# Semaphore bookkeeping in layer 0 and the expert block, and the allocation scope of the raw gate buffer

A Trainium2 kernel in raw Bass, reviewed for correctness before it was run.

## The reference

~~~python
import numpy as np
import jax
import jax.numpy as jnp
def _softmax(x, axis=-1):
    return jax.nn.softmax(x, axis=axis)
def _gelu(x):
    return jax.nn.gelu(x, approximate=True)
def _silu(x):
    return jax.nn.silu(x)
def _sigmoid(x):
    return jax.nn.sigmoid(x)
def _layernorm(x, axis=-1, eps=1e-05):
    m = jnp.mean(x, axis=axis, keepdims=True)
    v = jnp.var(x, axis=axis, keepdims=True)
    return (x - m) / jnp.sqrt(v + eps)
def _scatter_add(tgt, idx, src, axis=0):
    return tgt.at[idx].add(src)
def _segment_sum(src, seg, n):
    return jax.ops.segment_sum(src, seg, n)
kernel_name = 'mk_flamingo_gated_d2_seqx_r4_9e6c19'
def setup_inputs(seed: int=0):
    np.random.seed(seed)
    _w = jnp.asarray
    def _rec_inputs():
        import jax
        import jax.numpy as jnp
        _rk = jax.random.key(seed)
        x = -0.0002928 + 1 * jax.random.normal(jax.random.fold_in(_rk, 1), (4, 512, 256), jnp.float32)
        _lenS = 512 - jax.random.randint(jax.random.fold_in(_rk, 7), (4,), 0, max(1, 512 // 4) + 1, jnp.int32)
        _lenS2 = 512 - jax.random.randint(jax.random.fold_in(_rk, 8), (4,), 0, max(1, 512 // 4) + 1, jnp.int32)
        _ctx_2048P = jax.random.normal(jax.random.fold_in(_rk, 11), (4, 16, 512), jnp.float32)
        _ctx_2048c = jax.random.dirichlet(jax.random.fold_in(_rk, 511), 0.3 * jnp.ones((16,), jnp.float32), (4, 512))
        _ctx_2048t = jnp.einsum('bsk,bkd->bsd', _ctx_2048c, _ctx_2048P)
        _ctx_2048t = _ctx_2048t * jax.lax.rsqrt(jnp.mean(jnp.square(_ctx_2048t)) + 1e-12) * 0.953939
        ctx_2048 = -0.000514642 + 1.00011 * (_ctx_2048t + 0.3 * jax.random.normal(jax.random.fold_in(_rk, 611), (4, 512, 512), jnp.float32))
        _g = jax.random.normal(jax.random.fold_in(_rk, 9001), (2, 2), jnp.float32)
        _g = jnp.sign(_g) * jnp.maximum(jnp.abs(_g), 1.0) + (_g == 0) * 1.0
        g_xattn = _g[0]
        g_ffn = _g[1]
        return (x, ctx_2048, g_xattn, g_ffn)
    x, ctx_2048, g_xattn, g_ffn = _rec_inputs()
    def _L0_xattn_setup():
        import jax, jax.numpy as jnp
        import numpy as np
        NUM_HEADS = 16
        key = jax.random.key(seed)
        ks = jax.random.split(key, 5)
        dim = 256
        B, N, N_c = (4, 256, 64)
        x = jax.random.normal(ks[0], (B, N, dim), dtype=jnp.float32)
        context = jax.random.normal(ks[1], (B, N_c, 2 * dim), dtype=jnp.float32)
        w_qkv = jax.random.normal(ks[2], (3 * dim, dim), dtype=jnp.float32) * 0.02
        w_proj = jax.random.normal(ks[3], (dim, dim), dtype=jnp.float32) * 0.02
        b_proj = jax.random.normal(ks[4], (dim,), dtype=jnp.float32) * 0.02
        return {'x': x, 'context': context, 'w_qkv': w_qkv, 'w_proj': w_proj, 'b_proj': b_proj}
    _L0_xattn_all = _L0_xattn_setup()
    _L0_xattn_in = {k: v for k, v in _L0_xattn_all.items() if k in ('w_qkv', 'w_proj', 'b_proj')}
    del _L0_xattn_all
    def _L0_ffn_setup():
        import jax, jax.numpy as jnp
        import numpy as np
        D_MODEL = 256
        M = 64
        INNER = 16
        key = jax.random.key(seed)
        ks = jax.random.split(key, 9)
        def init(k, shape, fan_in):
            bound = 1.0 / np.sqrt(fan_in)
            return jax.random.uniform(k, shape, jnp.float32, -bound, bound)
        x = jax.random.normal(ks[0], (16, 1024, D_MODEL), dtype=jnp.float32)
        Win = init(ks[1], (D_MODEL, M), D_MODEL)
        bin_ = init(ks[2], (M,), D_MODEL)
        W1 = init(ks[3], (M, INNER), 1)
        b1 = init(ks[4], (M, INNER), 1)
        W2 = init(ks[5], (M, INNER), INNER)
        b2 = init(ks[6], (M,), INNER)
        Wout = init(ks[7], (M, D_MODEL), M)
        bout = init(ks[8], (D_MODEL,), M)
        return {'x': x, 'Win': Win, 'bin_': bin_, 'W1': W1, 'b1': b1, 'W2': W2, 'b2': b2, 'Wout': Wout, 'bout': bout}
    _L0_ffn_all = _L0_ffn_setup()
    _L0_ffn_in = {k: v for k, v in _L0_ffn_all.items() if k in ('Win', 'bin_', 'W1', 'b1', 'W2', 'b2', 'Wout', 'bout')}
    del _L0_ffn_all
    def _L1_xattn_setup():
        import jax, jax.numpy as jnp
        import numpy as np
        B, N, DIM = (8, 1024, 256)
        M, CTX = (64, 512)
        HEADS, DH = (16, 64)
        INNER = HEADS * DH
        EPS = 1e-06
        def _split_heads(t):
            b, n, _ = t.shape
            return t.reshape(b, n, HEADS, DH).transpose(0, 2, 1, 3)
        key = jax.random.key(seed)
        ks = jax.random.split(key, 6)
        x = jax.random.normal(ks[0], (B, N, DIM), dtype=jnp.float32)
        context = jax.random.normal(ks[1], (B, M, CTX), dtype=jnp.float32)
        Wq = jax.random.normal(ks[2], (DIM, INNER), dtype=jnp.float32) / np.sqrt(DIM)
        Wkv = jax.random.normal(ks[3], (CTX, 2 * INNER), dtype=jnp.float32) / np.sqrt(CTX)
        null_kv = jax.random.normal(ks[4], (2, DH), dtype=jnp.float32) / np.sqrt(2.0)
        Wout = jax.random.normal(ks[5], (INNER, DIM), dtype=jnp.float32) / np.sqrt(INNER)
        ln_scale = jnp.ones((DIM,), dtype=jnp.float32)
        ln_bias = jnp.zeros((DIM,), dtype=jnp.float32)
        return {'x': x, 'context': context, 'Wq': Wq, 'Wkv': Wkv, 'null_kv': null_kv, 'Wout': Wout, 'ln_scale': ln_scale, 'ln_bias': ln_bias}
    _L1_xattn_all = _L1_xattn_setup()
    _L1_xattn_in = {k: v for k, v in _L1_xattn_all.items() if k in ('Wq', 'Wkv', 'null_kv', 'Wout', 'ln_scale', 'ln_bias')}
    del _L1_xattn_all
    def _L1_ffn_setup():
        import jax, jax.numpy as jnp
        import numpy as np
        B, T, D = (1, 256, 256)
        E, S, H = (8, 2, 1024)
        key = jax.random.key(seed)
        kx, kg, k1, k2, k3 = jax.random.split(key, 5)
        X = jax.random.normal(kx, (B, T, D), jnp.float32)
        Wg = jax.random.normal(kg, (D, E), jnp.float32) * 0.02
        bg = jnp.zeros((E,), jnp.float32)
        W1 = jax.random.normal(k1, (E, D, H), jnp.float32) * 0.02
        W3 = jax.random.normal(k3, (E, D, H), jnp.float32) * 0.02
        W2 = jax.random.normal(k2, (E, H, D), jnp.float32) * 0.02
        return {'X': X, 'Wg': Wg, 'bg': bg, 'W1': W1, 'W2': W2, 'W3': W3}
    _L1_ffn_all = _L1_ffn_setup()
    _L1_ffn_in = {k: v for k, v in _L1_ffn_all.items() if k in ('Wg', 'bg', 'W1', 'W2', 'W3')}
    del _L1_ffn_all
    return {'x': x, 'ctx_2048': ctx_2048, 'g_xattn': g_xattn, 'g_ffn': g_ffn, 'L0_xattn_w_qkv': _L0_xattn_in['w_qkv'], 'L0_xattn_w_proj': _L0_xattn_in['w_proj'], 'L0_xattn_b_proj': _L0_xattn_in['b_proj'], 'L0_ffn_Win': _L0_ffn_in['Win'], 'L0_ffn_bin_': _L0_ffn_in['bin_'], 'L0_ffn_W1': _L0_ffn_in['W1'], 'L0_ffn_b1': _L0_ffn_in['b1'], 'L0_ffn_W2': _L0_ffn_in['W2'], 'L0_ffn_b2': _L0_ffn_in['b2'], 'L0_ffn_Wout': _L0_ffn_in['Wout'], 'L0_ffn_bout': _L0_ffn_in['bout'], 'L1_xattn_Wq': _L1_xattn_in['Wq'], 'L1_xattn_Wkv': _L1_xattn_in['Wkv'], 'L1_xattn_null_kv': _L1_xattn_in['null_kv'], 'L1_xattn_Wout': _L1_xattn_in['Wout'], 'L1_xattn_ln_scale': _L1_xattn_in['ln_scale'], 'L1_xattn_ln_bias': _L1_xattn_in['ln_bias'], 'L1_ffn_Wg': _L1_ffn_in['Wg'], 'L1_ffn_bg': _L1_ffn_in['bg'], 'L1_ffn_W1': _L1_ffn_in['W1'], 'L1_ffn_W2': _L1_ffn_in['W2'], 'L1_ffn_W3': _L1_ffn_in['W3']}
def reference(x, ctx_2048, g_xattn, g_ffn, L0_xattn_w_qkv, L0_xattn_w_proj, L0_xattn_b_proj, L0_ffn_Win, L0_ffn_bin_, L0_ffn_W1, L0_ffn_b1, L0_ffn_W2, L0_ffn_b2, L0_ffn_Wout, L0_ffn_bout, L1_xattn_Wq, L1_xattn_Wkv, L1_xattn_null_kv, L1_xattn_Wout, L1_xattn_ln_scale, L1_xattn_ln_bias, L1_ffn_Wg, L1_ffn_bg, L1_ffn_W1, L1_ffn_W2, L1_ffn_W3):
    import jax
    import jax.numpy as jnp
    def _L0_xattn_ref(x, context, w_qkv, w_proj, b_proj):
        import jax, jax.numpy as jnp
        import numpy as np
        NUM_HEADS = 16
        B, N, C = x.shape
        H = NUM_HEADS
        D = C // H
        scale = D ** (-0.5)
        qkv = (x @ w_qkv.T).reshape(B, N, 3, H, D).transpose(2, 0, 3, 1, 4)
        q, k, v = (qkv[0], qkv[1], qkv[2])
        N_c = context.shape[1]
        kv = context.reshape(B, N_c, 2, H, D).transpose(2, 0, 3, 1, 4)
        extra_k, extra_v = (kv[0], kv[1])
        k = jnp.concatenate([extra_k, k], axis=2)
        v = jnp.concatenate([extra_v, v], axis=2)
        dtype = q.dtype
        attn = jnp.einsum('bhnd,bhmd->bhnm', q * scale, k).astype(jnp.float32)
        attn = jax.nn.softmax(attn, axis=-1).astype(dtype)
        out = jnp.einsum('bhnm,bhmd->bhnd', attn, v)
        out = out.transpose(0, 2, 1, 3).reshape(B, N, C)
        return out @ w_proj.T + b_proj
    def _L0_ffn_ref(x, Win, bin_, W1, b1, W2, b2, Wout, bout):
        import jax, jax.numpy as jnp
        import numpy as np
        D_MODEL = 256
        M = 64
        INNER = 16
        s = jnp.einsum('btd,dm->btm', x, Win) + bin_
        h = jax.nn.relu(s[..., None] * W1 + b1)
        g = jnp.einsum('btmh,mh->btm', h, W2) + b2
        out = jnp.einsum('btm,md->btd', g, Wout) + bout
        return out
    def _L1_xattn_ref(x, context, Wq, Wkv, null_kv, Wout, ln_scale, ln_bias):
        import jax, jax.numpy as jnp
        import numpy as np
        B, N, DIM = (8, 1024, 256)
        M, CTX = (64, 512)
        HEADS, DH = (16, 64)
        INNER = HEADS * DH
        EPS = 1e-06
        def _split_heads(t):
            b, n, _ = t.shape
            return t.reshape(b, n, HEADS, DH).transpose(0, 2, 1, 3)
        scale = DH ** (-0.5)
        b = x.shape[0]
        q = _split_heads(jnp.einsum('bnd,df->bnf', x, Wq))
        kv = jnp.einsum('bmc,cf->bmf', context, Wkv)
        k, v = jnp.split(kv, 2, axis=-1)
        k, v = (_split_heads(k), _split_heads(v))
        nk = jnp.broadcast_to(null_kv[0], (b, HEADS, 1, DH))
        nv = jnp.broadcast_to(null_kv[1], (b, HEADS, 1, DH))
        k = jnp.concatenate((nk, k), axis=-2)
        v = jnp.concatenate((nv, v), axis=-2)
        q = q * scale
        sim = jnp.einsum('bhid,bhjd->bhij', q, k)
        attn = jax.nn.softmax(sim, axis=-1)
        out = jnp.einsum('bhij,bhjd->bhid', attn, v)
        out = out.transpose(0, 2, 1, 3).reshape(b, -1, INNER)
        out = jnp.einsum('bnf,fd->bnd', out, Wout)
        mu = jnp.mean(out, axis=-1, keepdims=True)
        var = jnp.var(out, axis=-1, keepdims=True)
        out = (out - mu) * jax.lax.rsqrt(var + EPS) * ln_scale + ln_bias
        return out
    def _L1_ffn_ref(X, Wg, bg, W1, W2, W3):
        import jax, jax.numpy as jnp
        import numpy as np
        B, T, D = (1, 256, 256)
        E, S, H = (8, 2, 1024)
        logits = jnp.einsum('btd,de->bte', X, Wg) + bg
        topv, topi = jax.lax.top_k(logits, S)
        w = jax.nn.softmax(topv, axis=-1)
        xs = X[:, :, None, :] * w[..., None]
        out = X
        for e in range(E):
            h = jax.nn.silu(jnp.einsum('btsd,dh->btsh', xs, W1[e])) * jnp.einsum('btsd,dh->btsh', xs, W3[e])
            y = jnp.einsum('btsh,hd->btsd', h, W2[e])
            mask = (topi == e)[..., None]
            out = out + jnp.where(mask, y, 0.0).sum(axis=2)
        return out
    x = x + jnp.tanh(g_xattn[0]) * _L0_xattn_ref(_layernorm(x, axis=-1), ctx_2048, L0_xattn_w_qkv, L0_xattn_w_proj, L0_xattn_b_proj)
    x = x + jnp.tanh(g_ffn[0]) * _L0_ffn_ref(_layernorm(x, axis=-1), L0_ffn_Win, L0_ffn_bin_, L0_ffn_W1, L0_ffn_b1, L0_ffn_W2, L0_ffn_b2, L0_ffn_Wout, L0_ffn_bout)
    x = x + jnp.tanh(g_xattn[1]) * _L1_xattn_ref(_layernorm(x, axis=-1), ctx_2048, L1_xattn_Wq, L1_xattn_Wkv, L1_xattn_null_kv, L1_xattn_Wout, L1_xattn_ln_scale, L1_xattn_ln_bias)
    x = x + jnp.tanh(g_ffn[1]) * _L1_ffn_ref(_layernorm(x, axis=-1), L1_ffn_Wg, L1_ffn_bg, L1_ffn_W1, L1_ffn_W2, L1_ffn_W3)
    return x
_drawn_inputs = setup_inputs
def setup_inputs(seed=0):
    import zlib
    import numpy as np
    out = dict(_drawn_inputs(seed))
    spreads = {'g_ffn': (-1.0, 0.2),
     'L1_xattn_ln_scale': (1.0, 0.2),
     'L1_xattn_ln_bias': (0.0, 0.1),
     'L1_ffn_bg': (0.0, 0.8)}
    factors = {'L0_xattn_w_qkv': 8.0,
     'L0_xattn_b_proj': 4.984,
     'L0_ffn_bin_': 8.0,
     'L1_xattn_null_kv': 8.0,
     'L1_ffn_Wg': 3.984,
     'L1_ffn_W1': 3.273,
     'L1_ffn_W2': 3.252,
     'L1_ffn_W3': 3.283}
    for name, (base, spread) in spreads.items():
        noise = np.random.default_rng([zlib.crc32(name.encode()), seed]).standard_normal(out[name].shape)
        drawn = base * np.exp(spread * noise) if base else spread * noise
        out[name] = jnp.asarray(drawn.astype(out[name].dtype))
    for name, factor in factors.items():
        out[name] = (out[name] * factor).astype(out[name].dtype)
    return out
~~~

## The kernel before

This version passed the check below.

Parts that the change does not touch are left out, as marked.

~~~python
from contextlib import ExitStack
import concourse.bass as bass
from concourse import mybir
F32 = mybir.dt.float32
F32R = mybir.dt.float32r
U32 = mybir.dt.uint32
ALU = mybir.AluOpType
ACT = mybir.ActivationFunctionType
AX_X = mybir.AxisListType.X
P = 128
BANK = 512
LN_EPS = 1e-5
LN_OUT_EPS = 1e-6
RSQRT_MAGIC = 0x5F3759DF
ROW_PAD = 16
class Shapes:
    def __init__(self, x, ctx, w_win, w_router, moe_w1, null_kv, wq1):
        self.B, self.N, self.D = x.shape
        self.M, self.C = ctx.shape[1], ctx.shape[2]
        self.TT = self.N // P
        self.T = self.B * self.TT
        self.DC = self.D // P
# ... lines 23 to 33 left out
class Norm:
    STEPS = 3
# ... lines 36 to 69 left out
    return last
def layer0(nc, s, g, bank, wide, dram):
    T, H, DH, N, D = s.TT, s.H, s.DH0, s.N, s.D
    ST = 64
    M_ROW = 2 * DH
    LAST = slice(M_ROW + 1, M_ROW + 1 + DH)
    SLOTS = 3
    PAIRS, QUADS = H // 2, H // 4
    KT = s.KT0
    SCALE = float(DH) ** -0.5
    PT_RING = 6
    with ExitStack() as ctx:
        def sb(name, shape, dt=F32):
            return ctx.enter_context(nc.sbuf_tensor("l0_" + name, shape, dt))
        def sem(name):
            return ctx.enter_context(nc.semaphore(name))
        w_qkv = sb("w_qkv", [P, s.DC, 3 * D])
        w_proj = sb("w_proj", [P, s.DC, D])
        b_proj = sb("b_proj", [P, D])
        w_in = sb("w_in", [P, s.DC, P])
        w_out = sb("w_out", [P, D])
        b_out = sb("b_out", [P, D])
        b_in = sb("b_in", [P, 1])
        w1 = sb("w1", [P, 8])
        b1 = sb("b1", [P, 8])
        w2 = sb("w2", [P, 8])
        b2 = sb("b2", [P, 1])
        ctx_sb = sb("ctx_sb", [P, T, 2 * D])
        xn = sb("xn", [P, T, D])
        xT = sb("xT", [P, s.DC, N])
        ffn_xn = sb("ffn_xn", [P, T, D])
        ffn_xT = sb("ffn_xT", [P, s.DC, N])
        q_stack = sb("q_stack", [P, T, H, ST])
        k_stack = sb("k_stack", [P, 2, H, ST])
        kT = sb("kT", [P, PAIRS, KT * P], F32R)
        qT = sb("qT", [P, SLOTS, 4, N], F32R)
        max_cols = sb("max_cols", [P, T, P])
        v_ones = sb("v_ones", [P, KT, H, 2 * DH])
        probs = sb("probs", [P, PT_RING, 2, N])
        pv = sb("pv", [P, N])
        o_tok = sb("o_tok", [P, T, H, DH])
        recip = sb("recip", [P, T, 4])
        oT = sb("oT", [P, s.DC, N])
        tile_max = sb("tile_max", [P, T, H, 2])
        units = sb("units", [P, 2, N])
        gated = sb("gated", [P, N])
        s_in = sb("s_in", [P, N])
        x_bias = sb("x_bias", [P, T, D])
        stats = sb("stats", [P, T, 6])
        mv = sb("mv", [P, T, 2])
        work = sb("work", [P, 4, T])
        norm = Norm(nc, T, stats, mv, work)
        norm_ffn = Norm(nc, T, sb("ffn_stats", [P, T, 6]), sb("ffn_mv", [P, T, 2]), sb("ffn_work", [P, 4, T]))
        gates_loaded = sem("gates_loaded")
        gates_ready = sem("gates_ready")
        x_loaded = [sem(f"x_loaded_{b}") for b in range(s.B)]
        biases_loaded = sem("l0_biases_loaded")
        loaded = sem("l0_weights_loaded")
        ctx_ready = sem("l0_ctx_ready")
        xn_ready = sem("l0_xn_ready")
        xT_psum = sem("l0_xT_psum")
        xT_act = sem("l0_xT_act")
        xT_dve = sem("l0_xT_dve")
        qk_psum = sem("l0_qk_psum")
        v_psum = sem("l0_v_psum")
        qk_split = sem("l0_qk_split")
        v_copied = sem("l0_v_copied")
        q_split = sem("l0_q_split")
        split = sem("l0_split")
        dup = sem("l0_dup")
        tr_psum = sem("l0_tr_psum")
        tr_act = sem("l0_tr_act")
        max_psum = sem("l0_max_psum")
        max_read = sem("l0_max_read")
        negmax = sem("l0_negmax")
        negmaxT = sem("l0_negmaxT")
        rows_act = sem("l0_rows_act")
        rows_dve = sem("l0_rows_dve")
        q_psum = sem("l0_q_psum")
        q_ready = sem("l0_q_ready")
        s_psum = sem("l0_s_psum")
        exp_done = sem("l0_exp_done")
        pv_done = sem("l0_pv_done")
        pv_copied = sem("l0_pv_copied")
        o_psum = sem("l0_o_psum")
        o_ready = sem("l0_o_ready")
        bias_added = sem("l0_bias_added")
        oT_psum = sem("l0_oT_psum")
        oT_act = sem("l0_oT_act")
        oT_dve = sem("l0_oT_dve")
        proj_psum = sem("l0_proj_psum")
        resid = sem("l0_resid")
        xn2_ready = sem("l0_xn2_ready")
        xT2_psum = sem("l0_xT2_psum")
        xT2_act = sem("l0_xT2_act")
        xT2_dve = sem("l0_xT2_dve")
        sin_psum = sem("l0_sin_psum")
        sin_ready = sem("l0_sin_ready")
        unit_ready = sem("l0_unit_ready")
        unit_used = sem("l0_unit_used")
        ffn_psum = sem("l0_ffn_psum")
        ffn_done = sem("l0_ffn_done")
        NI = s.KT0
        NCTX = s.KT0 - T
        EARLY = 2
        def tokens(b):
            return g["x"][:, b * T:(b + 1) * T, :]
        def item_banks(i):
            return 4 if i < NCTX and i % 2 == 0 else 6
        def projected(t):
            return (bank(4), bank(5)) if t % 2 == 0 else (bank(2), bank(3))
        def split_parts(src, dst, low):
            src = src.rearrange("p (h d) -> p h d", h=H)
            nc.vector.tensor_copy(dst[:, :, 0:DH].bitcast(F32R), src)
            nc.vector.drain()
            return nc.vector.tensor_tensor(dst[:, :, low], src, dst[:, :, 0:DH], ALU.subtract)
        def split_keys(src, kt):
            return split_parts(src, k_stack[:, kt % 2], slice(DH, 2 * DH))
        def split_context(dve, b, t):
            if t >= 2:
                dve.wait_ge(tr_psum, b * NI + t - 1)
            split_keys(ctx_sb[:, t, 0:D], t).then_inc(split, 1)
        def norm_tokens(dve, b):
            dve.drain()
            norm.statistics(dve, lambda t: tokens(b)[:, t, :], LN_EPS)
            for t in range(T):
                norm.apply(xn[:, t, :], tokens(b)[:, t, :], t).then_inc(xn_ready, 1)
        def copy_high(pool, b, kt):
            pool.wait_ge(split, b * (NCTX + T) + kt + 1)
            k = k_stack[:, kt % 2]
            nc.gpsimd.tensor_copy(k[:, :, LAST], k[:, :, 0:DH]).then_inc(dup, 1)
        with nc.Block() as block:
            @block.sync
            def _(sp):
                def load_tokens(b):
                    sp.dma_start(tokens(b), dram["x"][b].rearrange("(t p) n -> p t n", p=P)).then_inc(x_loaded[b], 16)
                load_tokens(0)
                sp.dma_start(ctx_sb[:], dram["ctx"][0].rearrange("(t p) n -> p t n", p=P)).then_inc(ctx_ready, 16)
                for i in range(2):
                    for j, name in enumerate(("g_xattn", "g_ffn")):
                        sp.dma_start(g["gates_raw"][:, 2 * i + j:2 * i + j + 1],
                                     dram[name][i:i + 1].partition_broadcast(P)).then_inc(gates_loaded, 16)
                sp.dma_start(b_proj[:], dram["b_proj"].partition_broadcast(P)).then_inc(biases_loaded, 16)
                sp.dma_start(b_out[:], dram["b_out"].partition_broadcast(P)).then_inc(biases_loaded, 16)
                sp.dma_start(w_qkv[:], dram["w_qkvT"].rearrange("(c p) n -> p c n", p=P)).then_inc(loaded, 16)
                sp.dma_start(w_proj[:], dram["w_projT"].rearrange("(c p) n -> p c n", p=P)).then_inc(loaded, 16)
                for half in range(2):
                    sp.dma_start(w_in[:, :, half * s.FM:(half + 1) * s.FM],
                                 dram["w_in"].rearrange("(c p) n -> p c n", p=P)).then_inc(loaded, 16)
                    rows = slice(half * s.FM, (half + 1) * s.FM)
                    sp.dma_start(w_out[rows, :], dram["w_out"]).then_inc(loaded, 16)
                    sp.dma_start(b_in[rows, :], dram["b_in"].unsqueeze(1)).then_inc(loaded, 16)
                    for dst, src in ((w1, "w1"), (b1, "b1"), (w2, "w2")):
                        sp.dma_start(dst[rows, :], dram[src][:, 8 * half:8 * half + 8]).then_inc(loaded, 16)
                sp.dma_start(b2[0:s.FM, :], dram["b2"].unsqueeze(1)).then_inc(loaded, 16)
                for b in range(1, s.B):
                    load_tokens(b)
                sp.wait_ge(loaded, 16 * 15)
                for b in range(1, s.B):
                    sp.wait_ge(x_loaded[b], 16)
            @block.scalar
            def _(act):
                act.wait_ge(gates_loaded, 64)
                nc.scalar.activation(g["gates"][:], g["gates_raw"][:], ACT.Tanh).then_inc(gates_ready, 1)
            @block.vector
            def _(dve):
                nc.vector.memset(k_stack[:], 0.0)
                dve.drain()
                nc.vector.memset(k_stack[:, :, :, M_ROW:M_ROW + 1], 1.0)
                dve.wait_ge(x_loaded[0], 16)
                norm_tokens(dve, 0)
                dve.wait_ge(ctx_ready, 16)
                for t in range(EARLY):
                    split_context(dve, 0, t)
                nc.vector.memset(q_stack[:], 0.0)
                dve.wait_ge(gates_ready, 1)
                dve.wait_ge(biases_loaded, 32)
                nc.vector.tensor_scalar(b_proj[:], b_proj[:], g["gates"][:, 0:1], None, ALU.mult)
                nc.vector.tensor_scalar(b_out[:], b_out[:], g["gates"][:, 1:2], None, ALU.mult)
            @block.gpsimd
            def _(pool):
                nc.gpsimd.memset(g["ident"][:], 0.0)
                nc.gpsimd.memset(v_ones[:], 1.0)
                nc.gpsimd.memset(qT[:].bitcast(F32), 0.0)
                nc.gpsimd.memset(max_cols[:], 0.0)
                pool.drain()
                nc.gpsimd.memset(b2[s.FM:P, :], 0.0)
                pool.drain()
                nc.gpsimd.affine_select(out=g["ident"][:], in_=g["ident"][:], compare_op=ALU.not_equal, fill=1.0,
                                        base=0, pattern=[[-1, P]], channel_multiplier=1)
                for t in range(EARLY):
                    copy_high(pool, 0, t)
        for b in range(s.B + 1):
            before, now = b >= 1, b < s.B
            with nc.Block() as block:
                @block.tensor
                def _(pe):
# ... lines 267 to 338 left out
                    if before:
                        pe.wait_ge(unit_used, b * 8)
                        for t in range(T):
                            nc.tensor.matmul(result(t), gated[:, t * P:(t + 1) * P], w_out[:],
                                             start=True, stop=True).then_inc(ffn_psum, 1)
                    if now:
                        for t in range(T):
# ... lines 346 to 349 left out
                def _(act):
# ... lines 351 to 368 left out
                    if before:
                        act.wait_ge(sin_ready, b)
                        for i in range(8):
                            if i >= 2:
                                act.wait_ge(unit_used, 8 * (b - 1) + i - 1)
                            nc.scalar.activation(units[:, i % 2, :], s_in[:], ACT.Relu, bias=b1[:, i:i + 1],
                                                 scale=w1[:, i:i + 1]).then_inc(unit_ready, 1)
                    if now:
                        for t in range(T):
# ... lines 378 to 407 left out
                def _(dve):
                    def result(t):
                        return bank(t // 2)[:, t % 2 * D:(t % 2 + 1) * D]
                    def add_result(ready, t, gate):
                        dve.wait_ge(ready, (b - 1) * T + (t // 2 + 1) * 2)
                        x_t = tokens(b - 1)[:, t, :]
# ... lines 414 to 426 left out
                    if before:
                        for t in range(T):
                            dve.wait_ge(bias_added, 2 * (b - 1) * T + t + 1)
                            add_result(proj_psum, t, g["gates"][:, 0:1]).then_inc(resid, 1)
                        dve.drain()
                        norm_ffn.statistics(dve, lambda t: tokens(b - 1)[:, t, :], LN_EPS)
                        for t in range(T):
                            norm_ffn.apply(ffn_xn[:, t, :], tokens(b - 1)[:, t, :], t).then_inc(xn2_ready, 1)
                        dve.wait_ge(xT2_psum, 2 * b)
                        nc.vector.tensor_copy(ffn_xT[:, 1, :], bank(3)).then_inc(xT2_dve, 1)
                    if now:
                        split_context(dve, b, 3)
                    if before:
                        dve.wait_ge(sin_psum, b)
                        nc.vector.tensor_scalar(s_in[:], bank(2), b_in[:, 0:1], None, ALU.add).then_inc(sin_ready, 1)
                    if now:
                        dve.wait_ge(xT_psum, 2 * b + 2)
                        nc.vector.tensor_copy(xT[:, 1, :], bank(5)).then_inc(xT_dve, 1)
                    if before:
                        for i in range(8):
                            dve.wait_ge(unit_ready, 8 * (b - 1) + i + 1)
                            if i == 0:
                                nc.vector.tensor_scalar(gated[:], units[:, 0, :], w2[:, 0:1], b2[:, 0:1], ALU.mult,
                                                        ALU.add).then_inc(unit_used, 1)
                            else:
                                dve.drain()
                                nc.vector.scalar_tensor_tensor(out=gated[:], in0=units[:, i % 2, :], scalar=w2[:, i:i + 1],
                                                               in1=gated[:], op0=ALU.mult, op1=ALU.add).then_inc(unit_used, 1)
                    if now:
                        split_projected(0)
                    if before:
                        dve.wait_ge(bias_added, 2 * b * T)
                        for t in range(T):
                            add_result(ffn_psum, t, g["gates"][:, 1:2]).then_inc(ffn_done, 1)
                    if now:
                        for t in range(1, T):
                            split_projected(t)
            if not now:
                break
            UNITS = QUADS * KT * 2
            MAXES = H * T * 2
            FIRST_BANKS = (4, 5, 0, 1, 2, 3)
            def max_bank(n):
                return FIRST_BANKS[n % len(FIRST_BANKS)] if n < 8 * T else 4 + n % 2
            COVER = 2
            STACK_AT = (3, 5)
            with nc.Block() as block:
                @block.tensor
                def _(pe):
                    def stack_queries(quad, c):
                        p = 2 * quad + c
                        if p >= 1:
                            pe.wait_ge(q_ready, b * PAIRS + p)
                        for t in range(T):
                            src = q_stack[:, t].rearrange("p h r -> p (h r)")
                            last = nc.tensor.transpose(bank(7)[:, t * P:(t + 1) * P],
                                                       src[:, p * P:(p + 1) * P], g["ident"][:])
                        last.then_inc(q_psum, 1)
                    def transpose_max(quad):
                        pe.wait_ge(negmax, b * QUADS + quad + 1)
                        pe.wait_ge(q_ready, b * PAIRS + min(2 * quad + 4, PAIRS))
                        if quad >= 2:
                            pe.wait_ge(o_ready, b * QUADS + quad - 1)
                        for t in range(T):
# ... lines 491 to 570 left out
                def _(act):
# ... lines 572 to 592 left out
                    for quad in range(QUADS):
                        for u in range(2 * KT):
# ... lines 595 to 598 left out
                            nc.scalar.activation(probs[:, n % PT_RING], wide(2 * (n % 2)), ACT.Exp,
                                                 scale=SCALE).then_inc(exp_done, 1)
                            if u % 2 and u // 2 in STACK_AT and quad + 2 < QUADS:
                                place_queries(quad + 2, STACK_AT.index(u // 2))
# ... lines 603 to 650 left out
def layer1(nc, s, g, bank, dram):
    T, H, DH, N, D = s.TT, s.H, s.DH1, s.N, s.D
    PAIRS = H // 2
    KT = s.KT1
    SCALE = float(DH) ** -0.5
    RING = 8
    UNITS = 2 * KT
    NULL_COL = DH // 2
    ident, x_resid, gates, routed = g["ident"], g["x"], g["gates"], g["routed"][:, :, 0:s.D]
    with ExitStack() as ctx:
        def sb(name, shape, dt=F32):
            return ctx.enter_context(nc.sbuf_tensor("l1_" + name, shape, dt))
        def sem(name):
            return ctx.enter_context(nc.semaphore(name))
# ... lines 665 to 737 left out
        with nc.Block() as block:
# ... lines 739 to 928 left out
            def _(act):
# ... lines 930 to 948 left out
                def null_probs(g, j):
# ... lines 950 to 952 left out
                    row = j * DH + NULL_COL
                    last = nc.scalar.activation(null_p[:, j, :], bank(2)[row:row + 1, :], ACT.Exp, scale=SCALE)
                    if j == 1:
                        last.then_inc(null_exp, 1)
# ... lines 957 to 961 left out
                for b in range(s.B):
# ... lines 963 to 970 left out
                    for p in range(PAIRS):
                        g = b * PAIRS + p
                        parts = high_parts(g + 1) if p + 1 < PAIRS else iter(())
                        for u in range(UNITS):
                            n = g * UNITS + u
                            act.wait_ge(s_psum, n + 1)
                            if n >= RING:
# ... lines 978 to 980 left out
                                act.wait_ge(summed, back_g + 1)
                            nc.scalar.activation(probs[:, n % RING, :], bank(n % 2), ACT.Exp, scale=SCALE).then_inc(exp_done, 1)
                            if u == UNITS - 2:
                                for j in range(2):
# ... lines 985 to 1026 left out
            def _(dve):
# ... lines 1028 to 1079 left out
                def prepare_biases():
                    dve.wait_ge(small_loaded, 16 * 4)
                    nc.vector.tensor_scalar(ln_scale[:], ln_scale[:], gates[:, 2:3], None, ALU.mult)
                    nc.vector.tensor_scalar(ln_bias[:], ln_bias[:], gates[:, 2:3], None, ALU.mult).then_inc(biases_ready, 1)
                    dve.wait_ge(filled, 1)
                def prepare_w_null(c):
# ... lines 1086 to 1135 left out
def experts(nc, s, g, bank, dram, out):
    T, D, E, N, B = s.T, s.D, s.E, s.N, s.B
    TB = s.TT
    NB = T // TB
    TOP = 2
    ROWS = 256
    HALVES = ROWS // P
    TILES = TOP * T * P // ROWS + E - 1
    MOST = -(-T * P // ROWS)
    FT = s.FT
    PIECE = 2
    W_SLOTS = 8
    SPLITS = 8
    AHEAD = 5
    DELAY = 2
    WIDE = D + ROW_PAD
    xs_dram = nc.dram_tensor("moe_sorted_x", [TILES * ROWS, WIDE], F32).ap()
    RESULTS = TILES * ROWS
    y_dram = nc.dram_tensor("moe_y", [RESULTS + TOP * T * P, D], F32).ap()
    with ExitStack() as ctx:
        def sb(name, shape, dt=F32):
            return ctx.enter_context(nc.sbuf_tensor("moe_" + name, shape, dt))
        def sem(name):
            return ctx.enter_context(nc.semaphore(name))
# ... lines 1160 to 1173 left out
        top = sb("top", [P, 4, T])
        weight = sb("weight", [P, TOP, T])
        sums = sb("sums", [P, 2, T + 1, E])
        full = sb("full", [P, E, MOST])
        n_tiles = sb("n_tiles", [P, 2, E + 1])
        past = sb("past", [P, TILES, E])
        tile_expert = sb("tile_expert", [P, TILES])
        expert_ids = sb("expert_ids", [P, TILES], U32)
        slot = sb("slot", [P, TOP, T])
        slot_ids = sb("slot_ids", [P, TOP, T], U32)
        first_rows = sb("first_rows", [P, T, WIDE])
        token_places = sb("token_places", [P, TOP, T], U32)
        row_places = sb("row_places", [P, TILES, HALVES], U32)
        places = sb("places", [P, 3, HALVES], U32)
        rows = (first_rows, xn)
        w13 = sb("w13", [P, W_SLOTS, 2 * s.DC, PIECE * P])
        w2 = sb("w2", [P, W_SLOTS, PIECE, D])
        stats = sb("stats", [P, TB, 6])
        mv = sb("mv", [P, TB, 2])
        work = sb("work", [P, 4, TB])
        norm = Norm(nc, TB, stats, mv, work)
        loaded = sem("moe_router_loaded")
        zeroed = sem("moe_zeroed")
        cleared = sem("moe_cleared")
        xn_ready = sem("moe_xn_ready")
        xT_psum = sem("moe_xT_psum")
        xT_act = sem("moe_xT_act")
        xT_dve = sem("moe_xT_dve")
        lg_psum = sem("moe_lg_psum")
        tops = sem("moe_tops")
        exped = sem("moe_exped")
        either_ready = sem("moe_either_ready")
        prefix_psum = sem("moe_prefix_psum")
        weights_ready = sem("moe_weights_ready")
        first_scaled = sem("moe_first_scaled")
        second_scaled = sem("moe_second_scaled")
        ids_ready = sem("moe_ids_ready")
        scattered = sem("moe_scattered")
        with ExitStack() as inner:
            xT = inner.enter_context(nc.sbuf_tensor("moe_xT", [P, s.DC, T * P], F32))
            cmp = inner.enter_context(nc.sbuf_tensor("moe_cmp", [P, T, E, E], F32))
            tie = inner.enter_context(nc.sbuf_tensor("moe_tie", [P, T, E, E], F32))
            with nc.Block() as block:
                @block.sync
                def _(sp):
                    sp.dma_start(w_router[:], dram["w_router"].rearrange("(c p) n -> p c n", p=P)).then_inc(loaded, 16)
                    sp.dma_start(b_router[:], dram["b_router"].partition_broadcast(P)).then_inc(loaded, 16)
                    sp.wait_ge(zeroed, 1)
                    sp.dma_start(xs_dram.rearrange("(n p) d -> p n d", p=P),
                                 zeros[:].unsqueeze(1).to_broadcast([P, TILES * HALVES, WIDE])).then_inc(cleared, 16)
                @block.gpsimd
                def _(pool):
                    nc.gpsimd.memset(zeros[:], 0.0).then_inc(zeroed, 1)
                    nc.gpsimd.memset(before[:], 1.0)
                    nc.gpsimd.memset(ones[:], 1.0)
                    nc.gpsimd.memset(lower[:], 1.0)
                    nc.gpsimd.iota(steps[:], pattern=[[ROWS, MOST]], base=0, channel_multiplier=0,
                                   allow_small_or_imprecise_dtypes=True)
                    nc.gpsimd.iota(token_places[:], pattern=[[T * P, TOP], [P, T]], base=RESULTS, channel_multiplier=1)
                    nc.gpsimd.iota(row_places[:], pattern=[[ROWS, TILES], [P, HALVES]], base=0, channel_multiplier=1)
                    for k in range(TOP):
                        nc.gpsimd.memset(rows[k][:, :, D:WIDE], 0.0)
                    nc.gpsimd.iota(tile_no[:], pattern=[[1, TILES]], base=0, channel_multiplier=0,
                                   allow_small_or_imprecise_dtypes=True)
                    pool.drain()
                    nc.gpsimd.affine_select(out=before[:], in_=before[:], compare_op=ALU.is_gt, fill=0.0, base=0,
                                            pattern=[[1, E], [-1, E]], channel_multiplier=0)
# ... lines 1241 to 1282 left out
            with nc.Block() as block:
                @block.vector
                def _(dve):
# ... lines 1286 to 1312 left out
                    dve.drain()
                    nc.vector.reciprocal(weight[:, 0, :], top[:, 0, :])
                    dve.drain()
                    nc.vector.tensor_tensor(weight[:, 1, :], top[:, 3, :], weight[:, 0, :],
                                            ALU.mult).then_inc(weights_ready, 1)
                    dve.wait_ge(prefix_psum, 2)
# ... lines 1319 to 1328 left out
                    nc.vector.tensor_tensor(full[:], sums[:, src, T, :].unsqueeze(2).to_broadcast([P, E, MOST]),
                                            steps[:].unsqueeze(1).to_broadcast([P, E, MOST]), ALU.is_gt)
                    nc.vector.tensor_tensor(work8[:], sums[:, src, 0:T, :],
                                            bank(0)[:, 0:T * E].rearrange("p (t e) -> p t e", t=T), ALU.add)
                    dve.drain()
                    nc.vector.memset(n_tiles[:, 0, 0:1], 0.0)
                    nc.vector.reduce_sum(n_tiles[:, 0, 1:E + 1], full[:], AX_X)
                    src, d = 0, 1
                    while d <= E:
                        dve.drain()
                        nc.vector.tensor_copy(n_tiles[:, 1 - src, 0:d], n_tiles[:, src, 0:d])
                        nc.vector.tensor_tensor(n_tiles[:, 1 - src, d:E + 1], n_tiles[:, src, d:E + 1],
                                                n_tiles[:, src, 0:E + 1 - d], ALU.add)
                        src, d = 1 - src, 2 * d
                    dve.drain()
                    nc.vector.tensor_tensor(past[:], tile_no[:].unsqueeze(2).to_broadcast([P, TILES, E]),
                                            n_tiles[:, src, 1:E + 1].unsqueeze(1).to_broadcast([P, TILES, E]), ALU.is_ge)
                    nc.vector.tensor_scalar(n_tiles[:, 1 - src, 0:E], n_tiles[:, src, 0:E], float(ROWS), None, ALU.mult)
                    dve.drain()
                    nc.vector.reduce_sum(tile_expert[:], past[:], AX_X)
                    nc.vector.tensor_tensor(work8[:], work8[:], n_tiles[:, 1 - src, 0:E].unsqueeze(1).to_broadcast([P, T, E]),
                                            ALU.add)
                    dve.drain()
                    nc.vector.tensor_scalar(expert_ids[:], tile_expert[:], float(E - 1), None, ALU.min)
                    for k in range(TOP):
                        nc.vector.tensor_tensor(chosen[:, k], chosen[:, k], work8[:], ALU.mult)
                    dve.drain()
                    for k in range(TOP):
                        nc.vector.reduce_sum(slot[:, k, :], chosen[:, k], AX_X)
                    dve.drain()
                    nc.vector.tensor_copy(slot_ids[:], slot[:]).then_inc(ids_ready, 1)
                    for t in range(T):
                        nc.vector.scalar_tensor_tensor(out=g["x"][:, t, :], in0=xn[:, t, 0:D], scalar=g["gates"][:, 3:4],
                                                       in1=g["x"][:, t, :], op0=ALU.mult, op1=ALU.add)
                @block.scalar
                def _(act):
                    act.wait_ge(tops, 1)
                    nc.scalar.activation(top[:, 3, :], top[:, 2, :], ACT.Exp).then_inc(exped, 1)
                    act.wait_ge(weights_ready, 1)
                    for t in range(T):
                        nc.scalar.activation(first_rows[:, t, 0:D], xn[:, t, 0:D], ACT.Copy,
                                             scale=weight[:, 0, t:t + 1]).then_inc(first_scaled, 1)
                @block.tensor
                def _(pe):
                    pe.wait_ge(either_ready, 1)
                    flat = either[:].rearrange("p t e -> p (t e)")
                    nc.tensor.matmul(bank(0)[:, 0:T * E], lower[:], flat, start=True, stop=True).then_inc(prefix_psum, 1)
                    nc.tensor.matmul(bank(1)[:, 0:T * E], ones[:], flat, start=True, stop=True).then_inc(prefix_psum, 1)
        w13_hi = sb("w13_hi", [P, SPLITS, 2 * s.DC, P], F32R)
        w13_lo = sb("w13_lo", [P, SPLITS, 2 * s.DC, P], F32R)
        w2_hi = sb("w2_hi", [P, SPLITS, D], F32R)
        w2_lo = sb("w2_lo", [P, SPLITS, D], F32R)
        xs = sb("xs", [P, 2, HALVES, WIDE])
        xs_hi = sb("xs_hi", [P, 2, s.DC, ROWS], F32R)
        xs_lo = sb("xs_lo", [P, 2, s.DC, ROWS], F32R)
        gate = sb("gate", [P, 3, ROWS])
        hid = sb("hid", [P, 3, ROWS])
        hid_hi = sb("hid_hi", [P, 3, ROWS], F32R)
        hid_lo = sb("hid_lo", [P, 3, ROWS], F32R)
        y_sb = sb("y_sb", [P, 2, HALVES, D])
        w_ready = [sem(f"moe_w_ready_{i}") for i in range(W_SLOTS)]
        xs_ready = [sem(f"moe_xs_ready_{i}") for i in range(2)]
        w13_rounded = sem("moe_w13_rounded")
        w2_rounded = sem("moe_w2_rounded")
        w13_split = sem("moe_w13_split")
        w2_split = sem("moe_w2_split")
        xsT_psum = sem("moe_xsT_psum")
        xs_rounded = sem("moe_xs_rounded")
        xsT_ready = sem("moe_xsT_ready")
        up_psum = sem("moe_up_psum")
        gate_done = sem("moe_gate_done")
        hid_raw = sem("moe_hid_raw")
# ... lines 1401 to 1405 left out
        STEPS = TILES * FT
        PIECES = STEPS // PIECE
        def arrived(k):
            return (k // PIECE) % W_SLOTS, slice(k % PIECE * P, (k % PIECE + 1) * P), k % PIECE
        with nc.Block() as block:
# ... lines 1411 to 1487 left out
            def _(act):
# ... lines 1489 to 1498 left out
                for t in range(T):
                    nc.scalar.activation(xn[:, t, 0:D], xn[:, t, 0:D], ACT.Copy,
                                         scale=weight[:, 1, t:t + 1]).then_inc(second_scaled, 1)
                for k in range(AHEAD):
                    round_weights(k)
# ... lines 1504 to 1559 left out
            def _(pool):
# ... lines 1561 to 1566 left out
                for k in range(TOP):
                    for t in range(T):
                        if k == 1:
                            pool.wait_ge(second_scaled, t + 1)
                        nc.gpsimd.indirect_dma_start(
                            out=xs_dram, out_offset=bass.IndirectOffsetOnAxis(ap=slot_ids[:, k, t:t + 1], axis=0),
                            in_=rows[k][:, t, :], in_offset=None).then_inc(scattered, 16)
                def store_results(i):
# ... lines 1575 to 1593 left out
        with nc.Block() as block:
# ... lines 1595 to 1602 left out
                for b in range(NB):
                    load_results(act, 1, b)
            @block.vector
            def _(dve):
                for b in range(NB):
                    dve.wait_ge(results_loaded[b], 16 * TOP)
                    nc.vector.tensor_tensor(block_rows(first_rows, b), block_rows(first_rows, b), block_rows(xn, b), ALU.add)
                    dve.drain()
                    nc.vector.scalar_tensor_tensor(out=block_rows(g["x"], b), in0=block_rows(first_rows, b),
                                                   scalar=g["gates"][:, 3:4], in1=block_rows(g["x"], b), op0=ALU.mult,
                                                   op1=ALU.add).then_inc(fin, 1)
            @block.sync
            def _(sp):
                for b in range(NB):
                    load_results(sp, 0, b)
                for b in range(NB):
                    sp.wait_ge(fin, b + 1)
                    sp.dma_start(out[b].rearrange("(t p) n -> p t n", p=P), block_rows(g["x"], b)).then_inc(stored, 16)
                sp.wait_ge(stored, 16 * NB)
def flamingo(nc, dram, out):
    s = Shapes(dram["x"], dram["ctx"], dram["w_in"], dram["w_router"], dram["moe_w1"], dram["null_kv"], dram["wq"])
    with ExitStack() as ctx:
        def sb(name, shape, dt=F32):
            return ctx.enter_context(nc.sbuf_tensor(name, shape, dt))
        psum = ctx.enter_context(nc.psum_tensor("psum", [P, 8 * BANK], F32))
        def bank(i):
            return psum[:, i * BANK:(i + 1) * BANK]
        def wide(i):
            return psum[:, i * BANK:(i + 2) * BANK]
        g = {"x": sb("x_resid", [P, s.T, s.D]), "ident": sb("ident", [P, P]), "gates": sb("gates", [P, 4])}
        gates_raw = sb("gates_raw", [P, 4])
        g["gates_raw"] = gates_raw
        layer0(nc, s, g, bank, wide, dram)
        g["routed"] = sb("routed_xn", [P, s.T, s.D + ROW_PAD])
        layer1(nc, s, g, bank, dram)
        experts(nc, s, g, bank, dram, out)
def kernel(**inputs):
    import numpy as np
    import concourse.bacc as bacc
    from concourse.bass_utils import run_bass_kernel_spmd
    a = {k: np.asarray(v) for k, v in inputs.items()}
    arrays = {
        "x": a["x"], "ctx": a["ctx_2048"], "ctxT": a["ctx_2048"].transpose(0, 2, 1),
        "g_xattn": a["g_xattn"], "g_ffn": a["g_ffn"],
        "w_qkvT": a["L0_xattn_w_qkv"].T, "w_projT": a["L0_xattn_w_proj"].T, "b_proj": a["L0_xattn_b_proj"],
        "w_in": a["L0_ffn_Win"], "b_in": a["L0_ffn_bin_"], "w1": a["L0_ffn_W1"], "b1": a["L0_ffn_b1"],
        "w2": a["L0_ffn_W2"], "b2": a["L0_ffn_b2"], "w_out": a["L0_ffn_Wout"], "b_out": a["L0_ffn_bout"],
        "wq": a["L1_xattn_Wq"], "wkv": a["L1_xattn_Wkv"], "null_kv": a["L1_xattn_null_kv"], "wo": a["L1_xattn_Wout"],
        "ln_scale": a["L1_xattn_ln_scale"], "ln_bias": a["L1_xattn_ln_bias"],
        "w_router": a["L1_ffn_Wg"], "b_router": a["L1_ffn_bg"],
        "moe_w1": a["L1_ffn_W1"], "moe_w2": a["L1_ffn_W2"], "moe_w3": a["L1_ffn_W3"],
    }
    arrays = {f"in_{k}": np.ascontiguousarray(v) for k, v in arrays.items()}
    nc = bacc.Bacc("TRN2", target_bir_lowering=False, num_devices=1)
    dram = {k[3:]: nc.dram_tensor(k, v.shape, mybir.dt.from_np(v.dtype), kind="ExternalInput").ap()
            for k, v in arrays.items()}
    out = nc.dram_tensor("out_x", a["x"].shape, F32, kind="ExternalOutput").ap()
    flamingo(nc, dram, out)
    result = run_bass_kernel_spmd(nc, [arrays], core_ids=[0])
    return result.results[0]["out_x"]
~~~

## The change

The edit tidies the kernel's resources. It drops four semaphores that only counted progress (`qk_split`, `ffn_done`, `first_scaled`, `ids_ready`), together with the increments on them, and leaves the end of each `nc.Block()` to order their producers before later readers. It also allocates the raw gate scalars inside `layer0`, their only user, so that their SBUF space is free again for layer 1 and the experts.

~~~diff
--- before.py
+++ after.py
@@ -96,8 +96,9 @@
         b2 = sb("b2", [P, 1])
         ctx_sb = sb("ctx_sb", [P, T, 2 * D])
         xn = sb("xn", [P, T, D])
         xT = sb("xT", [P, s.DC, N])
+        gates_raw = sb("gates_raw", [P, 4])
         ffn_xn = sb("ffn_xn", [P, T, D])
         ffn_xT = sb("ffn_xT", [P, s.DC, N])
         q_stack = sb("q_stack", [P, T, H, ST])
         k_stack = sb("k_stack", [P, 2, H, ST])
@@ -131,9 +132,8 @@
         xT_act = sem("l0_xT_act")
         xT_dve = sem("l0_xT_dve")
         qk_psum = sem("l0_qk_psum")
         v_psum = sem("l0_v_psum")
-        qk_split = sem("l0_qk_split")
         v_copied = sem("l0_v_copied")
         q_split = sem("l0_q_split")
         split = sem("l0_split")
         dup = sem("l0_dup")
@@ -167,9 +167,8 @@
         sin_ready = sem("l0_sin_ready")
         unit_ready = sem("l0_unit_ready")
         unit_used = sem("l0_unit_used")
         ffn_psum = sem("l0_ffn_psum")
-        ffn_done = sem("l0_ffn_done")
         NI = s.KT0
         NCTX = s.KT0 - T
         EARLY = 2
         def tokens(b):
@@ -206,9 +205,9 @@
                 load_tokens(0)
                 sp.dma_start(ctx_sb[:], dram["ctx"][0].rearrange("(t p) n -> p t n", p=P)).then_inc(ctx_ready, 16)
                 for i in range(2):
                     for j, name in enumerate(("g_xattn", "g_ffn")):
-                        sp.dma_start(g["gates_raw"][:, 2 * i + j:2 * i + j + 1],
+                        sp.dma_start(gates_raw[:, 2 * i + j:2 * i + j + 1],
                                      dram[name][i:i + 1].partition_broadcast(P)).then_inc(gates_loaded, 16)
                 sp.dma_start(b_proj[:], dram["b_proj"].partition_broadcast(P)).then_inc(biases_loaded, 16)
                 sp.dma_start(b_out[:], dram["b_out"].partition_broadcast(P)).then_inc(biases_loaded, 16)
                 sp.dma_start(w_qkv[:], dram["w_qkvT"].rearrange("(c p) n -> p c n", p=P)).then_inc(loaded, 16)
@@ -229,9 +228,9 @@
                     sp.wait_ge(x_loaded[b], 16)
             @block.scalar
             def _(act):
                 act.wait_ge(gates_loaded, 64)
-                nc.scalar.activation(g["gates"][:], g["gates_raw"][:], ACT.Tanh).then_inc(gates_ready, 1)
+                nc.scalar.activation(g["gates"][:], gates_raw[:], ACT.Tanh).then_inc(gates_ready, 1)
             @block.vector
             def _(dve):
                 nc.vector.memset(k_stack[:], 0.0)
                 dve.drain()
@@ -456,9 +455,9 @@
                         split_projected(0)
                     if before:
                         dve.wait_ge(bias_added, 2 * b * T)
                         for t in range(T):
-                            add_result(ffn_psum, t, g["gates"][:, 1:2]).then_inc(ffn_done, 1)
+                            add_result(ffn_psum, t, g["gates"][:, 1:2])
                     if now:
                         for t in range(1, T):
                             split_projected(t)
             if not now:
@@ -1204,11 +1203,9 @@
         exped = sem("moe_exped")
         either_ready = sem("moe_either_ready")
         prefix_psum = sem("moe_prefix_psum")
         weights_ready = sem("moe_weights_ready")
-        first_scaled = sem("moe_first_scaled")
         second_scaled = sem("moe_second_scaled")
-        ids_ready = sem("moe_ids_ready")
         scattered = sem("moe_scattered")
         with ExitStack() as inner:
             xT = inner.enter_context(nc.sbuf_tensor("moe_xT", [P, s.DC, T * P], F32))
             cmp = inner.enter_context(nc.sbuf_tensor("moe_cmp", [P, T, E, E], F32))
@@ -1355,9 +1352,9 @@
                     dve.drain()
                     for k in range(TOP):
                         nc.vector.reduce_sum(slot[:, k, :], chosen[:, k], AX_X)
                     dve.drain()
-                    nc.vector.tensor_copy(slot_ids[:], slot[:]).then_inc(ids_ready, 1)
+                    nc.vector.tensor_copy(slot_ids[:], slot[:])
                     for t in range(T):
                         nc.vector.scalar_tensor_tensor(out=g["x"][:, t, :], in0=xn[:, t, 0:D], scalar=g["gates"][:, 3:4],
                                                        in1=g["x"][:, t, :], op0=ALU.mult, op1=ALU.add)
                 @block.scalar
@@ -1366,9 +1363,9 @@
                     nc.scalar.activation(top[:, 3, :], top[:, 2, :], ACT.Exp).then_inc(exped, 1)
                     act.wait_ge(weights_ready, 1)
                     for t in range(T):
                         nc.scalar.activation(first_rows[:, t, 0:D], xn[:, t, 0:D], ACT.Copy,
-                                             scale=weight[:, 0, t:t + 1]).then_inc(first_scaled, 1)
+                                             scale=weight[:, 0, t:t + 1])
                 @block.tensor
                 def _(pe):
                     pe.wait_ge(either_ready, 1)
                     flat = either[:].rearrange("p t e -> p (t e)")
@@ -1629,10 +1626,8 @@
             return psum[:, i * BANK:(i + 1) * BANK]
         def wide(i):
             return psum[:, i * BANK:(i + 2) * BANK]
         g = {"x": sb("x_resid", [P, s.T, s.D]), "ident": sb("ident", [P, P]), "gates": sb("gates", [P, 4])}
-        gates_raw = sb("gates_raw", [P, 4])
-        g["gates_raw"] = gates_raw
         layer0(nc, s, g, bank, wide, dram)
         g["routed"] = sb("routed_xn", [P, s.T, s.D + ROW_PAD])
         layer1(nc, s, g, bank, dram)
         experts(nc, s, g, bank, dram, out)
~~~

## The check

The check is the build for the chip, then a run in the instruction-level simulator with its race detector on. The run must end, and the outputs must be finite and agree with the reference within bounds. The ways it can end:

A. it passes
B. a data race: two accesses to the same memory (SBUF, PSUM or DRAM) that nothing orders, a PSUM bank conflict among them
C. a semaphore race: a wait that different increments can meet, or an increment or clear that is not ordered with a wait and can change what the wait sees
D. deadlock or hang: instructions wait on each other for ever, whether the build finds the cycle, the simulator stops, or the run times out
E. NaN or inf turns up in an output or on the way
F. wrong values: finite, but they differ from the reference by more than the check allows
G. a read of memory that was never written or still holds another tile's data, or an access out of bounds
H. the build refuses the kernel: no space, an operand or instruction that the hardware rules do not allow, or a check of the builder such as low-precision accumulation
I. the chip stops the program with an error

## The review, before the run

**Least trusted: writes that lose their increment and are read by another engine later.** There are three.

1. `nc.vector.tensor_copy(slot_ids[:], slot[:])` on VectorE is read by `indirect_dma_start` on GpSimd through `ap=slot_ids[:, k, t:t + 1]`.
   - The copy lies in one `nc.Block()` and the scatter in the next.
   - The visible scatter waits only for `second_scaled`, and only when `k == 1`. The k=0 scatters therefore already relied on the end of the Block.
   - An increment that nobody waits on orders nothing, so removing it removes no edge.

2. ScalarE writes `first_rows[:, t, 0:D]` for 16 values of t. GpSimd scatters `rows[0]`, which is `first_rows`, in the following Block.
   - The old `first_scaled` count has no visible wait.
   - In contrast, the k=1 rows are scaled in the same Block as their scatter. Their `second_scaled` increment and wait are both kept.

3. `add_result(ffn_psum, t, ...)` writes `tokens(b - 1)` and reads banks 0 and 1.
   - The later users of the tokens are layer 1 and the experts, in later Blocks.
   - The first increment series, `resid`, is kept on the projection pass, where readers in the same Block need it.
   - After the FFN results, the visible VectorE code goes on to `split_projected`, which uses banks 2 and 4 via `projected(t)`.

**Does the end of a Block really order unsignalled writes?** Unchanged code that already passed depends on it.
- `affine_select` into `g["ident"]` in the first Block carries no increment, yet TensorE transposes with it later.
- The gated `b_proj` and `b_out`, and `memset(q_stack[:], 0.0)`, are not signalled either.
- `slot_ids` and `first_rows` needed the same barrier before the change.

**Hidden waits.** Omitted lines are identical in both versions. A leftover `wait_ge` on a removed name would be a NameError while building. No visible line still names any of the four. `qk_split` loses only its declaration, so no visible increment or wait used it. A wait left in place with its increments gone could not deadlock, because the name no longer exists.

**Gate buffer.**
- `gates_raw` is declared before the closures that use it.
- Four DMAs fill columns `2 * i + j` = 0 to 3, adding 4 × 16 = 64 to `gates_loaded`. ScalarE waits for 64, then runs Tanh on all four columns, so nothing unwritten is read.
- `gates_ready` is still raised to 1 before VectorE uses `g["gates"]`.
- The persistent result `gates` stays in the outer scope, where layer 1 and the experts read columns 2 and 3.
- Every access to the raw buffer is in the first Block, so reuse of its bytes after `layer0` is far behind barriers.
- Layer 1's visible unpacking takes `ident`, `x`, `gates` and `routed`, not `gates_raw`.

**Space and alignment.**
- Layer 0's total barely changes, since the same 16 bytes per partition moved scope. A tally gives about 202 KB with `x_resid`, against the roughly 208 KiB usable that the Trainium skill's SBUF page gives.
- Later layers gain a little space.
- Some tensors may shift. fp32 needs 4-byte starts, which holds, and the change adds no operand with a stricter need.

**Other counts.** `loaded` gets 2 + 12 + 1 = 15 DMAs against `16 * 15`. `unit_used`, `sin_ready`, `bias_added` and `proj_psum` are untouched. Four fewer semaphores only relieve the semaphore limit.

**Same-engine hazards.** The statement after `slot_ids` reads `xn` and `g["x"]`, not `slot_ids`, so it needs no drain. VectorE and ScalarE both only read `xn[:, t, 0:D]` in that Block.

**Numerics.** No arithmetic, dtype or shape changes.

Chances: A 94%, B 2%, C 1%, D 0.5%, E 0.3%, F 0.4%, G 0.3%, H 1.3%, I 0.2%.

Forecast: A

## The result

The version passed the check.

## Which parts matter

Each of these was run through the same check:

- the change without its part at lines 1208 to 1359 (from `first_scaled = sem("moe_first_scaled")`) of the kernel before: passed the check

## Why

The change passes because the four removed semaphores had no waiter, so their increments never ordered anything. The raw gate buffer's traffic still sits where it did.

**`slot_ids`.** VectorE writes it with `nc.vector.tensor_copy(slot_ids[:], slot[:])`. GpSimd reads it in the following Block, through `ap=slot_ids[:, k, t:t + 1]`. After the change the name `ids_ready` no longer exists, and the left-out lines are the same in both versions. Any executed wait on that name would have stopped the build with a NameError, so the passing run shows there was none. The edge that orders this pair was the same before and after.

The run that leaves out lines 1208 to 1359 keeps the increment on `ids_ready`, and it also passes. With the increment or without it, the check ends the same way.

**`first_rows`.** ScalarE scales 16 rows of tiles (T = 4 × 4), and GpSimd scatters them as `rows[0]` in the next Block. The same partial run settles this semaphore more sharply. It keeps the line `first_scaled = sem("moe_first_scaled")` but drops the increments. A leftover wait for a positive value would have found the name and stalled for ever, yet the run ended.

The neighbouring `second_scaled` is a different case. ScalarE scales `xn` in the same Block as the k = 1 scatters, and `pool.wait_ge(second_scaled, t + 1)` orders them. Dropping that increment by mistake would leave GpSimd waiting for 1 on a count of 0. Dropping the wait as well would leave a race. Neither was run.

**The FFN result.** `add_result(ffn_psum, t, g["gates"][:, 1:2])` loses `ffn_done` but keeps its wait on `ffn_psum` inside `add_result`. It reads banks 0 and 1 and updates the residual tokens. In the attention Block that follows, `FIRST_BANKS = (4, 5, 0, 1, 2, 3)` uses those banks again. The removed increment played no part in that ordering either, since the name is gone and the build succeeds.

**`gates_raw`.** Four DMAs add 64 to `gates_loaded`, and `act.wait_ge(gates_loaded, 64)` stands before the Tanh. All four columns are therefore written before they are read. The result that layers 1 and the experts use, `g["gates"]`, stays in the outer scope. Moving that one inward as well would have let later tensors reuse its bytes while columns 2 and 3 were still needed; this was not run. A leftover use of `g["gates_raw"]` would have been a KeyError, and the build shows none executed.

**What is not settled.** No text printed above states what the end of an `nc.Block()` emits. The passes with the race detector on show that something orders the unsignalled writes before the next Block's readers. They do not show the mechanism. Only one part of the change was left out by itself.

## On a chip

A pass in the simulator leaves open whether the end of a Block waits on the chip for `slot_ids` and `first_rows` to land, or only for their instructions to be dispatched. The Trainium skill's PSUM page says that a sequencer-only instruction after an engine instruction is no completion signal, while a drain is. What the end of a Block emits is not shown, and no run on a chip is shown.

## The review in hindsight

The forecast was right. The deciding step was "An increment that nobody waits on orders nothing, so removing it removes no edge", backed by the remark that a leftover wait "would be a NameError while building".

One supporting argument was weaker than stated. To show that the end of a Block orders unsignalled writes, the review cited, among others, `affine_select` into `g["ident"]` and `memset(q_stack[:], 0.0)`. The first is followed on GpSimd by `copy_high`, whose copies do raise `dup`. The second is followed on VectorE by signalled work in later Blocks. Neither isolates the Block's end as the only order. The conclusion did not need them, because the removed semaphores had no waiters whatever a Block's end does.

## What to carry to other kernels

When a change deletes a semaphore, look for its waits first: if none exists, the increments ordered nothing, and the question becomes what already orders each write before its reader. Deleting the name along with the increments is a useful safeguard, since a forgotten wait then fails in the build instead of hanging. Keep the increments that something waits on, above all those whose reader sits in the same Block, and keep a buffer in the outer scope as long as any later layer reads it.
